# A change to a kernel

A Trainium2 kernel in raw Bass. Each change is traced through the code before it is run; then its result is given, and at the end why.

## The kernel

This version passes the check below. Parts that the changes do not touch are left out, as marked.

~~~python
from contextlib import ExitStack
import concourse.bass as bass
from concourse import mybir
F32 = mybir.dt.float32
F32R = mybir.dt.float32r
BF16 = mybir.dt.bfloat16
I32 = mybir.dt.int32
ALU = mybir.AluOpType
# ... lines 9 to 19 stand in the diff
    KT = 3
    KP = K // KT
    DT = D // 128
    FA = DC + 2
    FH = FA // 2
    E = lb_rows.shape[1]
    UNITS = down_t.shape[1]
    SHARED = UNITS - E
    BLOCK = GROUP * T
    NB = B // GROUP
    TURNS = NB - 5
# ... lines 31 to 36 stand in the diff
    CHUNK = gate_up_t.shape[1] // CHUNKS
    assert T * GROUP == BLOCK and KP * KT == K and LEAD + GROUP * TURNS + 5 <= B
# ... lines 39 to 42 left out
    with top:
        def sb(name, shape, dt=F32, where=top):
            return where.enter_context(nc.sbuf_tensor(name, shape, dt))
        def sem(name):
            return top.enter_context(nc.semaphore(name))
        X = sb("x_sb", [T, B, D])
        XNT = sb("xn_t_all", [128, DT, B * T])
# ... lines 50 to 60 stand in the diff
        sent = [sem(f"sent{j}") for j in range(GROUP)]
        slot_ready = sem("slot_ready")
        down_full = sem("down_full")
        def send(j):
# ... lines 65 to 69 left out
        with one:
            def s1(name, shape, dt=F32):
                return sb(name, shape, dt, one)
# ... lines 73 to 99 left out
            XNA = s1("x2_norm_all", [T, B, D])
# ... lines 101 to 117 left out
            SUM4 = s1("ahead_sum4", [T, GROUP, E, 4])
            SUM2 = s1("ahead_sum2", [T, GROUP, E, 2])
# ... lines 120 to 125 stand in the diff
            SS = s1("selected_scores", [T, GROUP, E])
# ... lines 127 to 152 left out
            cleared = sem("cleared")
# ... lines 154 to 190 left out
            base_ready = sem("base_ready")
            rows_ready = sem("rows_ready")
            choosing = sem("choosing")
            zeroed = sem("zeroed")
# ... lines 195 to 209 left out
            def need(eng, s, n, r, top_value, per=GROUP, apart=False):
                if isinstance(r, int):
                    n = min(n, top_value)
                    if n > 0:
                        eng.wait_ge(s, n)
                elif apart:
                    assert n > 0
                    eng.wait_ge(s, n + per * r)
                    eng.sem_inc(passed, 1)
                else:
                    assert n > 0
                    eng.wait_ge(s, n + per * r)
            def valid(b):
                return 0 <= b < B
            def steps(eng, step):
                for i in range(-5, LEAD):
                    step(i, 0)
                with eng.Fori(0, TURNS) as r:
                    for i in range(LEAD, LEAD + GROUP):
# ... lines 229 to 235 stand in the diff
                sp.dma_start(X[:, 0:GROUP, :], x_rows[:, 0:GROUP, :]).then_inc(x_first, 16)
                for j in range(4):
                    sp.dma_start(RAW[:, j, :, :], ctx_rows[:, j, :, :]).then_inc(raw_full[j], 16)
                two = lambda a: a.rearrange("(t p) n -> p t n", t=2)
                for dst, src in ((WQT[:, :, :], two(wq_t)), (WQ[:, :, :], two(wq)), (WKT[:, :, :], two(wk_t)),
# ... lines 241 to 252 stand in the diff
                    if valid(i + 5) and i + 5 >= GROUP:
                        b = i + 5
                        need(sp, ctx_ready, KT * (b - 3), r, KT * B, KT * GROUP)
                        sp.dma_start(RAW[:, b % 4, :, :], ctx_rows[:, b + GROUP * r, :, :])\
                            .then_inc(raw_full[b % 4], 16)
                    if isinstance(r, int) and 0 <= i + 2 < CHUNKS:
                        k = i + 2
                        if k >= 2:
                            sp.wait_ge(wlo_ready, k - 1)
                        sp.dma_start(STG[:, k % 2, :], gate_up_t[:, k * CHUNK:(k + 1) * CHUNK])\
                            .then_inc(stage_full[k % 2], 16)
                    if valid(i - 3):
                        b = i - 3
                        need(sp, xn_ready, b + 1, r, B)
                        sp.dma_start(XNA[:, b + GROUP * r, :], XN[:, b % 2, :]).then_inc(xna_full[b % 2], 16)
                    if valid(i - 11):
                        b = i - 11
                        need(sp, xna_full[b % 2], 16 * (b // 2 + 1), r, 16 * B // 2, 32, apart=True)
# ... lines 271 to 289 stand in the diff
                                        base=0, pattern=[[1, E], [-1, E]], channel_multiplier=0).then_inc(made, 1)
                nc.gpsimd.affine_select(out=P[:, 0, 0:T], in_=P[:, 0, 0:T], compare_op=ALU.is_gt, fill=0.0,
                                        base=0, pattern=[[1, T]], channel_multiplier=-1).then_inc(made, 1)
                pool.wait_ge(made, 4)
                pool.sem_inc(ranked, 1)
                def rank(s, r):
                    def then(k):
                        need(pool, ranking, 5 * s + k, r, 10 ** 6, 5)
                    need(pool, compared, 2 * s + 2, r, 2 * NB, 2)
                    nc.gpsimd.tensor_tensor(EQ[:, :, :, :], GE[:, :, :, :], GT[:, :, :, :], ALU.subtract)\
# ... lines 300 to 306 stand in the diff
                        .then_inc(ranking, 1)
                    then(3)
                    nc.gpsimd.tensor_tensor(SUM4[:, :, :, :], AHEAD[:, :, :, 0:4], AHEAD[:, :, :, 4:8], ALU.add)\
# ... lines 310 to 316 left out
                def step(i, r):
# ... lines 318 to 323 left out
                    if valid(i + 3):
# ... lines 325 to 327 left out
                        for t in range(KT):
                            nc.gpsimd.tensor_scalar(X2N[:, (i + 3) % 4, t, 0:DC], RAW[:, (i + 3) % 4, t, :],
                                                    RS[0:KP, j, t:t + 1], NM[0:KP, j, t:t + 1],
                                                    ALU.mult, ALU.add).then_inc(ctx_ready, 1)
                    if isinstance(r, int) and 0 <= i < CHUNKS:
                        pool.wait_ge(whi_ready, i + 1)
                        n = CHUNK // 128
                        nc.gpsimd.tensor_tensor(GUL[:, i * n:(i + 1) * n, :],
                                                STG[:, i % 2, :].rearrange("p (a b) -> p a b", b=128),
                                                GUH[:, i * n:(i + 1) * n, :].bitcast(F32),
                                                ALU.subtract).then_inc(wlo_ready, 1)
                    if i % 4 == 3 and 11 <= i < 11 + B:
                        rank((i - 11) // 4, r)
                    for first, js in ((14, (0, 1)), (15, (2,)), (16, (3,))):
# ... lines 342 to 348 stand in the diff
            @block.vector
            def _(dve):
# ... lines 351 to 359 left out
                def norms(i, r):
# ... lines 361 to 384 left out
                    if -4 <= i + 1 <= B + 2:
# ... lines 386 to 391 left out
                        nc.vector.tensor_scalar(VE[:, m, 4:5], MV[:, m, 4:5, 1], 1.0 + EPS, EPS * EPS, ALU.mult,
                                                ALU.add).then_inc(var_ready, 1)
                dve.sem_inc(off_ready, 1)
                dve.wait_ge(setup_full, 16 * N_SETUP)
                g2b = G2[:, :].unsqueeze(1).broadcast_to([128, DT, DC])
# ... lines 397 to 403 stand in the diff
                nc.vector.tensor_tensor(WVA[:, :, DC], tr_ps[:, 4:6], COL[:, 4, :], ALU.add).then_inc(aug_done, 1)
# ... lines 405 to 409 left out
                nc.vector.tensor_scalar(C[:, :], q_ps[0:FH, 0:2], SCALE, None, ALU.mult).then_inc(folded, 1)
                nc.vector.tensor_copy(VO[:, 0, :], ct_ps[0:FH, 0:D]).then_inc(vo_ready, 1)
                nc.vector.tensor_copy(VO[:, 1, :], o_ps[0:FH, 0:D]).then_inc(vo_ready, 1)
                dve.wait_ge(base_ready, 1)
# ... lines 414 to 425 left out
                def route(s, r):
# ... lines 427 to 430 left out
                    blk = bass.ds(s * GROUP + r * GROUP, GROUP)
# ... lines 432 to 447 left out
                def step(i, r):
# ... lines 449 to 477 left out
                    if valid(i - 2):
# ... lines 479 to 481 left out
                        nc.vector.scalar_tensor_tensor(out=X[:, b + GROUP * r, :], in0=o_ps[0:T, 0:D],
                                                       scalar=RL[:, b % 4:b % 4 + 1], in1=X[:, b + GROUP * r, :],
                                                       op0=ALU.mult, op1=ALU.add).then_inc(xmid_ready, 1)
# ... lines 485 to 489 left out
                    if i % 4 == 1 and 13 <= i < 13 + B:
                        s = (i - 13) // 4
# ... lines 492 to 514 stand in the diff
            @block.scalar
            def _(act):
                def step(i, r):
# ... lines 518 to 586 left out
            def _(pe):
# ... lines 588 to 616 left out
                def step(i, r):
# ... lines 618 to 718 left out
        two = ExitStack()
        with two:
            def s2(name, shape, dt=F32):
                return sb(name, shape, dt, two)
            PAIRS = NT // 2
            FIELD = 4
            GATE_UP = DT * 2 * 128
# ... lines 726 to 731 left out
            SG = s2("silu", [128, 2, BLOCK])
# ... lines 733 to 777 stand in the diff
            consts_full = sem("consts_full")
            tot_done = sem("tot_done")
            tot_ready = sem("tot_ready")
            mean_chain = sem("mean_chain")
# ... lines 782 to 789 stand in the diff
            xlo_ready = sem("xlo_ready")
# ... lines 791 to 798 left out
            tile_full = [sem(f"tile_full{j}") for j in range(4)]
# ... lines 800 to 806 left out
            thhi_ready = sem("tile_hidden_hi_ready")
# ... lines 808 to 814 stand in the diff
            stored = sem("stored")
            passed2 = sem("passed_a_wait2")
            def need(eng, s, n, r, per, apart=False):
                if isinstance(r, int):
                    if n > 0:
                        eng.wait_ge(s, n)
                else:
                    assert n > 0
                    eng.wait_ge(s, n + per * r)
# ... lines 824 to 830 stand in the diff
                with eng.Fori(0, turns) as r:
                    for i in range(first, first + 4):
                        step(i, r)
                for i in range(first + 4 * turns, PAIRS + DEPTH):
                    step(i, 0)
            def pair(p):
                return 0 <= p < PAIRS
            def blocks(eng, block_step):
# ... lines 839 to 842 left out
                for n in (NB - 2, NB - 1):
                    block_step(n, 0)
            block2 = two.enter_context(nc.Block())
# ... lines 846 to 858 stand in the diff
                        sp.dma_start(XT[:, p % 4, k, :], token_rows[bass.ds(row, TILE), :])\
                            .then_inc(tile_full[p % 4], 16)
# ... lines 861 to 903 stand in the diff
                    need(act, g_done, 2 * (n - 1), r, 4)
                    need(act, u_done, 2 * (n - 1), r, 4)
                    nc.scalar.activation(XSH[:, n % 2, :, :], XNT[:, :, bass.ds(n * BLOCK + 2 * BLOCK * r, BLOCK)],
                                         ACT.Copy).then_inc(xhi_ready, 1)
                def unit(n, u, r):
# ... lines 909 to 911 left out
                    nc.scalar.activation(SG[:, u, :], g_ps[:, u, 0:BLOCK], ACT.Silu).then_inc(silu_ready, 1)
# ... lines 913 to 920 left out
                def step(i, r):
                    if pair(i):
                        need(act, tt_done, i + 1, r, 4)
                        need(act, tg_done, i - 1, r, 4)
                        nc.scalar.activation(XTH[:, i % 2, :], d_ps[:, i % 2, :], ACT.Copy).then_inc(tthi_ready, 1)
                    if pair(i - 2):
                        p = i - 2
                        need(act, tht_done, p + 1, r, 4)
                        need(act, ty_done, p - 1, r, 4)
                        nc.scalar.activation(THH[:, p % 2, :], d_ps[:, 2 + p % 2, 0:2 * TILE], ACT.Copy)\
                            .then_inc(thhi_ready, 1)
                    if pair(i - 1):
                        p = i - 1
                        need(act, tg_done, p + 1, r, 4)
                        need(act, th_ready, p - 1, r, 4)
                        nc.scalar.activation(TSG[:, p % 2, :, :],
                                             g_ps[:, p % 2, :].rearrange("p (k g n) -> p k g n", k=2, g=2)[:, :, 0, :],
                                             ACT.Silu).then_inc(tsilu_ready, 1)
# ... lines 939 to 945 stand in the diff
                act.wait_ge(down_full, 16)
# ... lines 947 to 958 left out
            def _(dve):
# ... lines 960 to 975 left out
                def finish(n, r):
                    need(dve, d_done, SHARED * (n + 1), r, 4)
                    for j in range(GROUP):
# ... lines 979 to 992 stand in the diff
                    if n < NB - 1:
# ... lines 994 to 999 left out
                def step(i, r):
                    if pair(i):
                        need(dve, tthi_ready, i + 1, r, 4)
                        need(dve, tg_done, i - 1, r, 4)
                        nc.vector.tensor_tensor(XTL[:, i % 2, :], d_ps[:, i % 2, :], XTH[:, i % 2, :].bitcast(F32),
                                                ALU.subtract).then_inc(ttlo_ready, 1)
                    if pair(i - 2):
                        p = i - 2
                        need(dve, thhi_ready, p + 1, r, 4)
                        need(dve, ty_done, p - 1, r, 4)
                        nc.vector.tensor_tensor(THL[:, p % 2, :], d_ps[:, 2 + p % 2, 0:2 * TILE],
                                                THH[:, p % 2, :].bitcast(F32), ALU.subtract).then_inc(thlo_ready, 1)
                    if pair(i - 1):
                        p = i - 1
                        need(dve, tsilu_ready, p + 1, r, 4)
                        need(dve, tht_done, p - 1, r, 4)
# ... lines 1016 to 1021 stand in the diff
                                        AX.X, ALU.add).then_inc(tot_ready, 1)
                dve.wait_ge(tot_ready, 1)
                nc.vector.tensor_scalar(CNT[:, :], TOT[:, 1, :], 1.0, None, ALU.max).then_inc(mean_chain, 1)
# ... lines 1025 to 1027 left out
                nc.vector.tensor_tensor(WM[:, :], TOT[:, 0, :], INV[:, :], ALU.mult).then_inc(mean_ready, 1)
                for u in range(SHARED):
                    dve.wait_ge(dhi_ready, u + 1)
                    nc.vector.tensor_tensor(WDL[:, u, :], WD[:, u, :], WDH[:, u, :].bitcast(F32),
                                            ALU.subtract).then_inc(dlo_ready, 1)
# ... lines 1033 to 1049 stand in the diff
                dve.wait_ge(plan, 5)
                nc.vector.tensor_tensor(TE[:, :], TF[:, :], TC[:, :], ALU.add).then_inc(plan, 1)
                nc.vector.tensor_tensor(A1[:, :, :], tile, over_tiles(TF[:, :]), ALU.subtract).then_inc(plan, 1)
                dve.wait_ge(plan, 7)
                nc.vector.tensor_tensor(PAST[:, :, :], over_tiles(TE[:, :]), tile, ALU.is_le).then_inc(plan, 1)
                nc.vector.scalar_tensor_tensor(out=A2[:, :, :], in0=A1[:, :, :], scalar=float(TILE),
                                               in1=over_tiles(FL[:, :]), op0=ALU.mult, op1=ALU.min).then_inc(plan, 1)
                dve.wait_ge(plan, 9)
                nc.vector.tensor_reduce(TX[:, :], PAST[:, :, :], AX.X, ALU.add).then_inc(plan, 1)
                nc.vector.scalar_tensor_tensor(out=A1[:, :, :], in0=A2[:, :, :], scalar=0.0,
                                               in1=over_tiles(ER[:, :]), op0=ALU.max, op1=ALU.add).then_inc(plan, 1)
# ... lines 1061 to 1067 stand in the diff
                nc.vector.scalar_tensor_tensor(out=PK[:, :], in0=pairs[:, :, 1], scalar=float(1 << FIELD),
                                               in1=pairs[:, :, 0], op0=ALU.mult, op1=ALU.add).then_inc(plan, 1)
                dve.wait_ge(plan, 15)
                nc.vector.tensor_tensor(A2[:, :, :], A1[:, :, :], OH[:, :, :], ALU.mult).then_inc(plan, 1)
                dve.wait_ge(plan, 16)
                nc.vector.tensor_reduce(PAST[:, :, 0], A2[:, :, :], AX.X, ALU.add).then_inc(plan, 1)
                units = float(SHARED + (SHARED << FIELD))
# ... lines 1075 to 1080 stand in the diff
                nc.vector.scalar_tensor_tensor(out=TABF[:, 3:PAIRS + 3], in0=PK[:, :],
                                               scalar=float(GATE_UP << 2 * FIELD), in1=TABF[:, 3:PAIRS + 3],
# ... lines 1083 to 1088 stand in the diff
                    dve.wait_ge(dhi_ready, u + 1)
                    nc.vector.scalar_tensor_tensor(out=WDL[:, u, :], in0=WD[:, u, :],
# ... lines 1091 to 1126 stand in the diff
                add_returned(NB - 1, 1, 0)
            @block2.tensor
            def _(pe):
                def gate_up(n, u, r):
# ... lines 1131 to 1134 left out
                    for g, ps, free, done in ((0, g_ps, silu_ready, g_done), (1, u_ps, h_ready, u_done)):
                        need(pe, free, q - 1, r, 4)
                        k = 0
                        for kt in range(DT):
                            at = (u * DT + kt) * 2 + g
# ... lines 1140 to 1164 left out
                def step(i, r):
# ... lines 1166 to 1185 left out
                    if pair(i - 1):
# ... lines 1187 to 1190 left out
                        for k in range(2):
                            at = offset(table, k, GATE_UP)
# ... lines 1193 to 1201 left out
                    if pair(i - 3):
# ... lines 1203 to 1206 left out
                        for k in range(2):
                            at = offset(table, 2 + k, D)
# ... lines 1209 to 1220 left out
                down(0, 0, 0)
# ... lines 1222 to 1228 stand in the diff
                pe.wait_ge(ty_ready, PAIRS)
# ... lines 1230 to 1237 left out
def kernel(x, ctx_768, L0_xattn_ln1_g, L0_xattn_ln1_b, L0_xattn_ln2_g, L0_xattn_ln2_b, L0_xattn_Wq, L0_xattn_bq,
# ... lines 1239 to 1244 left out
    a = np.asarray
    T = x.shape[1]
# ... lines 1247 to 1253 stand in the diff
    up = np.concatenate([halves(L0_ffn_shared_up_w), a(L0_ffn_expert_up_w)])
    gate_up = np.stack([gate, up], axis=1).reshape(-1, 2, 128, 2, 128).transpose(4, 0, 3, 1, 2).reshape(128, -1)
    shared_down = a(L0_ffn_shared_down_w).T.reshape(2, 128, -1)
    down = np.concatenate([shared_down, a(L0_ffn_expert_down_w).transpose(0, 2, 1)]).transpose(1, 0, 2)
    ins = {
# ... lines 1259 to 1267 left out
        "lb_rows": np.broadcast_to(a(L0_ffn_lb_bias), (T, 8)),
# ... lines 1269 to 1274 stand in the diff
    for name, v in ins.items():
        v = np.ascontiguousarray(v)
# ... lines 1277 to 1284 stand in the diff
~~~

## The check

Each version is built for the chip and then run in the instruction-level simulator with its race detector on. The run must end, and the outputs must be finite and agree with the reference within bounds. A version can fail by a data race, a semaphore race, a deadlock, NaN or inf, wrong values, a read of memory that it has not written, or a refusal by the build. The simulator fills memory that was never written with NaN and refuses most reads of bytes that still belong to an earlier tile. The race detector takes semaphore waits and drains, with what follows from them, as order. Queue order serves between TensorE's matmuls and transposes, except in the row-tile case below; on another engine it does not order a compute instruction's write after an earlier compute instruction's read, whatever the distance. It also counts as data races, when nothing orders them, two engines on one PSUM bank and 32-partition quadrant, reads included; two matmuls from different row tiles of one tiling mode into one bank and quadrant; and two Pool instructions in which different Q7 cores both read or both write the same 16 partitions, the cores being counted from each operand's start partition. A wait on an engine's compute instruction covers its earlier compute instructions. Most reads of SBUF or PSUM bytes last written under another tensor's name are refused, padding included.

## Change 1, to the kernel above

~~~diff
--- before.py
+++ after.py
@@ -9,11 +9,13 @@
 ACT = mybir.ActivationFunctionType
 AX = mybir.AxisListType
 EPS = 1e-5
+NOWHERE = float(2 ** 20)
 GROUP = 4
 LEAD = 15
 TILE = 128
 def attention_and_experts(nc, x, ctx_in, wq_t, wq, wk_t, wk, wv_t, wv, wo, g2_rows, columns, b2_columns,
                           bo, gate_w_t, lb_rows, gate_up_t, down_t, region_rows, expert_ids, tile_ids, tile_starts,
+                          token_ids, row_ids,
                           expert_rows, token_rows, out):
     B, T, D = x.shape
     K, DC = ctx_in.shape[1:]
@@ -31,6 +33,7 @@
     R = B * T
     NT = tile_ids.shape[1]
     NK = tile_starts.shape[1]
+    SW = token_rows.shape[1]
     LAST = 42
     SCALE = float(D) ** -0.5
     CHUNKS = 8
@@ -50,11 +53,11 @@
         GUH = sb("gate_up_hi", [128, 2 * DT * UNITS, 128], F32R)
         GUL = sb("gate_up_lo", [128, 2 * DT * UNITS, 128], F32R)
         ROUTE = sb("route", [T, 2, B, E])
-        ROWS = sb("region_rows_all", [T, B, E])
         ID = sb("identity", [128, 128])
-        ER = sb("region_first", [T, E])
-        BEFORE = sb("before", [T, E, E])
-        SEND = sb("send", [128, GROUP, D])
+        ER = sb("region_first", [128, E])
+        BEFORE = sb("before", [128, E, E])
+        SEND = sb("send", [128, GROUP, SW])
+        TOKEN = sb("token_ids_sb", [T, B])
         SLOT = sb("send_rows", [T, GROUP, 2], I32)
         ONES = sb("ones", [T, 128])
         send_full = [sem(f"send_full{j}") for j in range(GROUP)]
@@ -120,6 +123,7 @@
             RK = s1("rank", [T, GROUP, E])
             SELB = s1("selected_bf", [T, GROUP, E], BF16)
             BASE = s1("region_next", [T, E])
+            ROWS = s1("region_rows_group", [T, GROUP, E])
             CH = s1("chosen_rows", [T, GROUP, E])
             CMAX = s1("chosen_max", [T, GROUP])
             CSUM = s1("chosen_sum", [T, GROUP])
@@ -229,7 +233,7 @@
                         step(i, r)
                 for i in range(LEAD + GROUP * TURNS, LAST):
                     step(i, 0)
-            N_SETUP = 13
+            N_SETUP = 14
             block = one.enter_context(nc.Block())
             @block.sync
             def _(sp):
@@ -241,12 +245,12 @@
                                  (WVT[:, :, :], two(wv_t)), (WK[:, :, :], two(wk)), (WV[:, :, :], two(wv)),
                                  (WO[:, :, :], two(wo)), (G2[:, :], g2_rows), (COL[:, :, :], columns),
                                  (B2C[:, :], b2_columns), (LBR[:, :], lb_rows), (GW[:, :, :], two(gate_w_t)),
-                                 (ER[:, :], region_rows)):
+                                 (ER[:, :], region_rows), (TOKEN[:, :], token_ids)):
                     sp.dma_start(dst, src).then_inc(setup_full, 16)
                 sp.dma_start(X[:, GROUP:B, :], x_rows[:, GROUP:B, :]).then_inc(x_rest, 16)
                 sp.wait_ge(vo_ready, 2)
                 sp.dma_start(VO[FH - 1:FH, 1, :], bo).then_inc(bo_full, 16)
-                sp.wait_ge(cleared, 4)
+                sp.wait_ge(cleared, 5)
                 for e in range(E):
                     sp.dma_start(token_rows[e * R:e * R + TILE, :], SEND[:, 0, :]).then_inc(zeroed, 16)
                 def step(i, r):
@@ -271,19 +275,22 @@
                         if b < GROUP and isinstance(r, int):
                             sp.wait_ge(zeroed, 16 * E)
                         need(sp, sent[b % 4], 32 * (b // 4), r, 10 ** 6, 32)
-                        sp.dma_start(SEND[0:T, b % 4, :], XNA[:, b + GROUP * r, :]).then_inc(send_full[b % 4], 16)
+                        sp.dma_start(SEND[0:T, b % 4, 0:D], XNA[:, b + GROUP * r, :]).then_inc(send_full[b % 4], 16)
                 steps(sp, step)
                 for i in range(LAST, B + 11):
                     step(i, 0)
                 sp.wait_ge(bo_full, 16)
+                for j in range(GROUP):
+                    sp.wait_ge(send_full[j], 16 * NB)
             @block.gpsimd
             def _(pool):
                 nc.gpsimd.memset(ID[:, :], 0.0).then_inc(cleared, 1)
                 nc.gpsimd.memset(BEFORE[:, :, :], 1.0).then_inc(cleared, 1)
-                nc.gpsimd.memset(SEND[:, 0, :], 0.0).then_inc(cleared, 1)
+                nc.gpsimd.memset(SEND[:, 0, 0:D], 0.0).then_inc(cleared, 1)
+                nc.gpsimd.memset(SEND[:, 0, D:SW], NOWHERE).then_inc(cleared, 1)
                 nc.gpsimd.memset(P[:, 0, 0:T], 1.0).then_inc(cleared, 1)
                 nc.gpsimd.memset(HALF[:, :], -0.5).then_inc(made, 1)
-                pool.wait_ge(cleared, 4)
+                pool.wait_ge(cleared, 5)
                 nc.gpsimd.affine_select(out=ID[:, :], in_=ID[:, :], compare_op=ALU.not_equal, fill=1.0, base=0,
                                         pattern=[[-1, 128]], channel_multiplier=1).then_inc(made, 1)
                 nc.gpsimd.affine_select(out=BEFORE[:, :, :], in_=BEFORE[:, :, :], compare_op=ALU.is_gt, fill=0.0,
@@ -300,7 +307,7 @@
                         .then_inc(ranking, 1)
                     then(1)
                     nc.gpsimd.tensor_tensor(EQB[:, :, :, :], EQ[:, :, :, :],
-                                            BEFORE[:, :, :].unsqueeze(1).broadcast_to([T, GROUP, E, E]),
+                                            BEFORE[0:T, :, :].unsqueeze(1).broadcast_to([T, GROUP, E, E]),
                                             ALU.mult).then_inc(ranking, 1)
                     then(2)
                     nc.gpsimd.tensor_tensor(AHEAD[:, :, :, :], GT[:, :, :, :], EQB[:, :, :, :], ALU.add)\
@@ -342,7 +349,7 @@
                         s = (i - first) // 4
                         if i % 4 == first % 4 and 0 <= s < NB - 1:
                             for j in js:
-                                need(pool, slot_ready, 2 * (s + 1), r, 2 * NB, 2, apart=True)
+                                need(pool, slot_ready, 4 * (s + 1), r, 4 * NB, 4, apart=True)
                                 need(pool, send_full[j], 16 * (s + 1), r, 16 * NB, 16, apart=True)
                                 send(j)
                 steps(pool, step)
@@ -397,7 +404,7 @@
                 nc.vector.tensor_tensor(WKA[:, :, 0:DC], WKT[:, :, :], g2b, ALU.mult).then_inc(aug_done, 1)
                 nc.vector.tensor_tensor(WVA[:, :, 0:DC], WVT[:, :, :], g2b, ALU.mult).then_inc(aug_done, 1)
                 nc.vector.tensor_scalar(G1S[:, :], COL[:, 0, :], SCALE, None, ALU.mult).then_inc(aug_done, 1)
-                nc.vector.tensor_copy(BASE[:, :], ER[:, :]).then_inc(base_ready, 1)
+                nc.vector.tensor_copy(BASE[:, :], ER[0:T, :]).then_inc(base_ready, 1)
                 dve.wait_ge(bias_done, 1)
                 nc.vector.tensor_tensor(TQ[:, :], tr_ps[:, 0:2], COL[:, 2, :], ALU.add).then_inc(aug_done, 1)
                 nc.vector.tensor_tensor(WKA[:, :, DC], tr_ps[:, 2:4], COL[:, 3, :], ALU.add).then_inc(aug_done, 1)
@@ -492,23 +499,27 @@
                         need(dve, off_done, s + 2, r, NB + 1, 1)
                         need(dve, off_ready, s + 1, r, NB + 1, 1)
                         blk = bass.ds(s * GROUP + r * GROUP, GROUP)
-                        nc.vector.tensor_tensor(ROWS[:, blk, :],
+                        nc.vector.tensor_tensor(ROWS[:, :, :],
                                                 q_ps[0:T, 0:GROUP * E].rearrange("p (a e) -> p a e", e=E),
                                                 BASE[:, :].unsqueeze(1).broadcast_to([T, GROUP, E]), ALU.add)\
                             .then_inc(rows_ready, 1)
                         need(dve, rows_ready, s + 1, r, NB, 1)
                         nc.vector.tensor_tensor(BASE[:, :], q_ps[0:T, GROUP * E:(GROUP + 1) * E], BASE[:, :], ALU.add)\
                             .then_inc(off_ready, 1)
-                        nc.vector.tensor_tensor(CH[:, :, :], ROWS[:, blk, :], ROUTE[:, 1, blk, :], ALU.mult)\
+                        nc.vector.tensor_tensor(CH[:, :, :], ROWS[:, :, :], ROUTE[:, 1, blk, :], ALU.mult)\
                             .then_inc(choosing, 1)
                         need(dve, choosing, 3 * s + 1, r, 10 ** 6, 3)
-                        need(dve, slot_ready, 2 * s, r, 2 * NB, 2)
+                        need(dve, slot_ready, 4 * s, r, 4 * NB, 4)
                         nc.vector.tensor_reduce(CMAX[:, :], CH[:, :, :], AX.X, ALU.max).then_inc(choosing, 1)
                         nc.vector.tensor_reduce(CSUM[:, :], CH[:, :, :], AX.X, ALU.add).then_inc(choosing, 1)
                         need(dve, choosing, 3 * s + 3, r, 10 ** 6, 3)
+                        if s == 0:
+                            dve.wait_ge(zeroed, 16 * E)
                         for j in range(GROUP):
                             need(dve, sent[j], 32 * s, r, 10 ** 6, 32)
                         nc.vector.tensor_copy(SLOT[:, :, 0], CMAX[:, :]).then_inc(slot_ready, 1)
+                        nc.vector.tensor_copy(SEND[0:T, :, D], TOKEN[:, blk]).then_inc(slot_ready, 1)
+                        nc.vector.tensor_copy(SEND[0:T, :, D + 1], CMAX[:, :]).then_inc(slot_ready, 1)
                         nc.vector.tensor_tensor(SLOT[:, :, 1], CSUM[:, :], CMAX[:, :], ALU.subtract)\
                             .then_inc(slot_ready, 1)
                 steps(dve, step)
@@ -733,45 +744,46 @@
             HF = s2("hidden", [128, 2, BLOCK])
             HH = s2("hidden_hi", [128, 2, BLOCK], F32R)
             HL = s2("hidden_lo", [128, 2, BLOCK], F32R)
-            XT = s2("tile_rows", [128, 4, 2, D])
             XTH = s2("tile_t_hi", [128, 2, 4 * TILE], F32R)
             XTL = s2("tile_t_lo", [128, 2, 4 * TILE], F32R)
-            TSG = s2("tile_silu", [TILE, 2, 2, TILE])
             TH = s2("tile_hidden", [TILE, 2, 2, TILE])
             THH = s2("tile_hidden_t_hi", [128, 2, 2 * TILE], F32R)
             THL = s2("tile_hidden_t_lo", [128, 2, 2 * TILE], F32R)
-            YO = s2("tile_out", [TILE, 2, 2, D])
-            YR = s2("returned", [T, GROUP, 2, D])
+            YR = s2("returned", [128, 2, 2, GROUP, D])
             TOT = s2("totals", [128, 2, E])
             CNT = s2("counts", [128, E])
             INV = s2("counts_inv", [128, E])
             WM = s2("mean_weight", [128, E])
-            EI = s2("expert_ids_sb", [T, E])
-            TI = s2("tile_ids_sb", [T, NT])
-            TS = s2("tile_starts_sb", [T, NK])
-            HAS = s2("has_tile", [T, E, NK])
-            TC = s2("tile_counts", [T, E])
-            TCB = s2("tile_counts_before", [T, E, E])
-            TF = s2("tile_first", [T, E])
-            TE = s2("tile_end", [T, E])
-            FL = s2("full_start", [T, E])
-            TX = s2("tile_expert", [T, NT])
-            TROW = s2("tile_row", [T, NT], I32)
-            PK = s2("pair_units", [T, PAIRS])
-            TABF = s2("tile_table_f", [T, PAIRS + 3])
-            TAB = s2("tile_table", [T, PAIRS + 3], I32)
-            LT = s2("last_tile_rows", [T, E])
-            SH = s2("last_tile_shift", [T, E])
-            FULL = s2("is_full", [T, E])
-            AD = s2("expert_offset", [T, E])
-            RMAX = s2("return_max", [T, B])
-            RSUM = s2("return_sum", [T, B])
-            BACK = s2("return_rows", [T, B, 2], I32)
-            BACKS = s2("return_rows_used", [T, 2, GROUP, 2], I32)
-            flat = YR[:, :, :, :].rearrange("p a k d -> p (a k d)")
-            PAST, A1, A2, OH = (flat[:, a * NT * E:(a + 1) * NT * E].rearrange("p (j e) -> p j e", e=E)
-                                for a in range(4))
-            RB = XT[0:T, 0, :, :].rearrange("p (w b) (c e) -> p w (b c) e", w=2, e=E)
+            EI = s2("expert_ids_sb", [128, E])
+            TI = s2("tile_ids_sb", [128, NT])
+            TS = s2("tile_starts_sb", [128, NK])
+            HAS = s2("has_tile", [128, E, NK])
+            TC = s2("tile_counts", [128, E])
+            TCB = s2("tile_counts_before", [128, E, E])
+            TF = s2("tile_first", [128, E])
+            TE = s2("tile_end", [128, E])
+            FL = s2("full_start", [128, E])
+            TX = s2("tile_expert", [128, NT])
+            TROW = s2("tile_row", [128, NT], I32)
+            PK = s2("pair_units", [128, PAIRS])
+            TABF = s2("tile_table_f", [128, PAIRS + 3])
+            TAB = s2("tile_table", [128, PAIRS + 3], I32)
+            ROWI = s2("row_ids_sb", [128, 1])
+            OVER = s2("tile_overlap", [128, NT])
+            ROWF = s2("tile_row_f", [128, NT])
+            SKIP = s2("tile_skip", [128, NT])
+            MINE = s2("tile_row_ids", [128, NT])
+            SECOND = s2("is_second", [128, 2, 2])
+            DESTF = s2("row_to_f", [128, 2, 2])
+            DEST = s2("row_to", [128, 4, 2], I32)
+            PAST = s2("past_expert", [128, NT, E])
+            flat = YR[:, :, :, :, :].rearrange("p n w a d -> p (n w a d)")
+            at_yo, at_sg = 8 * SW, 8 * SW + 4 * D
+            XT = flat[:, 0:at_yo].rearrange("p (s k d) -> p s k d", s=4, k=2)
+            YO = flat[:, at_yo:at_sg].rearrange("p (s k d) -> p s k d", s=2, k=2)
+            TSG = flat[:, at_sg:at_sg + 4 * TILE].rearrange("p (s k n) -> p s k n", s=2, k=2)
+            A1, A2, OH = (a.rearrange("p a b -> p (a b)")[:, 0:NT * E].rearrange("p (j e) -> p j e", e=E)
+                          for a in (SG[:, :, :], HF[:, :, :], TH[:, :, :, :].rearrange("p a b c -> p (a b) c")))
             g_ps = two.enter_context(nc.psum_tensor("g_ps", [128, 2, 512], F32))
             u_ps = two.enter_context(nc.psum_tensor("u_ps", [128, 2, 512], F32))
             d_ps = two.enter_context(nc.psum_tensor("d_ps", [128, GROUP, 512], F32))
@@ -782,8 +794,6 @@
             mean_ready = sem("mean_ready")
             plan = sem("plan")
             table_ready = sem("table_ready")
-            back_ready = sem("back_ready")
-            backs_ready = sem("backs_ready")
             dhi_ready = sem("dhi_ready")
             dlo_ready = sem("dlo_ready")
             xhi_ready = sem("xhi_ready")
@@ -808,7 +818,10 @@
             thlo_ready = sem("tile_hidden_lo_ready")
             ty_done = sem("tile_out_done")
             ty_ready = sem("tile_out_ready")
-            ty_stored = [sem(f"tile_out_stored{j}") for j in range(2)]
+            ty_sent = [sem(f"tile_out_sent{j}") for j in range(2)]
+            second_ready = sem("second_ready")
+            destf_ready = sem("destf_ready")
+            dest_ready = sem("dest_ready")
             returned = [sem(f"returned{j}") for j in range(2)]
             adding = sem("adding_returned")
             added = sem("added_returned")
@@ -824,7 +837,7 @@
                     if apart:
                         eng.sem_inc(passed2, 1)
             def tiles(eng, step):
-                first = 5
+                first = 6
                 turns = (PAIRS - 2 - first) // 4
                 for i in range(first):
                     step(i, 0)
@@ -846,13 +859,14 @@
             @block2.sync
             def _(sp):
                 sp.dma_start(WD[:, :, :], down_t).then_inc(down_full, 16)
-                for dst, src in ((EI, expert_ids), (TI, tile_ids), (TS, tile_starts)):
+                for dst, src in ((EI, expert_ids), (TI, tile_ids), (TS, tile_starts), (ROWI, row_ids)):
                     sp.dma_start(dst[:, :], src).then_inc(consts_full, 16)
                 for j in range(GROUP):
                     sp.wait_ge(sent[j], 32 * NB)
                 sp.wait_ge(table_ready, 1)
                 def load(p, r):
                     need(sp, tt_done, p - 3, r, 4, apart=True)
+                    need(sp, destf_ready, p - 3, r, 4, apart=True)
                     for k in range(2):
                         row = sp.value_load(TROW[0:1, bass.ds(2 * p + k + 8 * r, 1)], min_val=0,
                                             max_val=E * R - TILE)
@@ -861,43 +875,47 @@
                 def step(i, r):
                     if pair(i + 2):
                         load(i + 2, r)
-                    if pair(i - 4):
-                        p = i - 4
-                        need(sp, ty_ready, p + 1, r, 4, apart=True)
-                        sp.dma_start(expert_rows[bass.ds(2 * TILE * p + 8 * TILE * r, 2 * TILE), :]
-                                     .rearrange("(k p) d -> p k d", k=2), YO[:, p % 2, :, :])\
-                            .then_inc(ty_stored[p % 2], 16)
                 load(0, 0)
                 load(1, 0)
                 tiles(sp, step)
-                with sp.Fori(0, NB) as r:
-                    sp.wait_ge(added, 4 + 2 * r)
-                    rows = bass.ds(GROUP * r, GROUP)
+                for j in range(2):
+                    sp.wait_ge(ty_sent[j], 32 * PAIRS // 2)
+                back = expert_rows.rearrange("(w b t) d -> t w b d", w=2, t=T)
+                def fetch(n, r):
+                    need(sp, added, 2 * (n - 1), r, 4)
+                    for w in range(2):
+                        sp.dma_start(YR[0:T, n % 2, w, :, :], back[:, w, bass.ds(GROUP * n + 2 * GROUP * r, GROUP), :])\
+                            .then_inc(returned[n % 2], 16)
+                def store(n, r):
+                    need(sp, added, 2 * (n + 1), r, 4, apart=True)
+                    rows = bass.ds(GROUP * n + 2 * GROUP * r, GROUP)
                     sp.dma_start(out_rows[:, rows, :], X[:, rows, :]).then_inc(stored, 16)
+                fetch(0, 0)
+                fetch(1, 0)
+                with sp.Fori(0, (NB - 2) // 2) as r:
+                    for n in range(2):
+                        store(n, r)
+                        fetch(n + 2, r)
+                store(NB - 2, 0)
+                store(NB - 1, 0)
                 sp.wait_ge(stored, 16 * NB)
             @block2.gpsimd
             def _(pool):
-                pool.wait_ge(slot_ready, 2 * NB)
+                pool.wait_ge(slot_ready, 4 * NB)
                 for j in range(GROUP):
                     pool.wait_ge(send_full[j], 16 * NB)
                     send(j)
-                for j in range(2):
-                    pool.wait_ge(ty_stored[j], 16 * PAIRS // 2)
-                pool.wait_ge(back_ready, 2)
-                with pool.Fori(0, NB // 2) as r:
-                    for n in range(2):
-                        need(pool, added, 2 * n + 1, r, 4, apart=True)
-                        at = bass.ds(n * GROUP + 2 * GROUP * r, GROUP)
-                        nc.gpsimd.tensor_copy(BACKS[:, n, :, :], BACK[:, at, :]).then_inc(backs_ready, 1)
-                        need(pool, backs_ready, n + 1, r, 2, apart=True)
-                        for j in range(GROUP):
-                            if j % 2 == 0:
-                                need(pool, added, 2 * n + j // 2 + 1, r, 4, apart=True)
-                            for k in range(2):
-                                nc.gpsimd.indirect_dma_start(
-                                    YR[:, j, k, :], None, expert_rows,
-                                    bass.IndirectOffsetOnAxis(ap=BACKS[:, n, j, k:k + 1], axis=0),
-                                    bounds_check=NT * TILE - 1, oob_is_err=False).then_inc(returned[j // 2], 16)
+                def step(i, r):
+                    if pair(i - 4):
+                        p = i - 4
+                        need(pool, ty_ready, p + 1, r, 4, apart=True)
+                        need(pool, dest_ready, p + 1, r, 4, apart=True)
+                        for k in range(2):
+                            nc.gpsimd.indirect_dma_start(
+                                expert_rows, bass.IndirectOffsetOnAxis(ap=DEST[:, p % 4, k:k + 1], axis=0),
+                                YO[:, p % 2, k, :], None, bounds_check=2 * R - 1, oob_is_err=False)\
+                                .then_inc(ty_sent[p % 2], 16)
+                tiles(pool, step)
             @block2.scalar
             def _(act):
                 def halves(n, r):
@@ -939,7 +957,7 @@
                     if pair(i - 3):
                         p = i - 3
                         need(act, ty_done, p + 1, r, 4)
-                        need(act, ty_stored[p % 2], 16 * (p // 2), r, 32)
+                        need(act, ty_sent[p % 2], 32 * (p // 2), r, 64)
                         nc.scalar.activation(YO[:, p % 2, :, :].rearrange("p k d -> p (k d)"), u_ps[:, p % 2, :],
                                              ACT.Copy).then_inc(ty_ready, 1)
                 halves(0, 0)
@@ -979,14 +997,12 @@
                         row = GROUP * n + j + 2 * GROUP * r
                         nc.vector.tensor_tensor(X[:, row, :], d_ps[0:T, j, 0:D], X[:, row, :], ALU.add)\
                             .then_inc(fin_ready, 1)
-                def add_returned(n, half, r):
-                    rows = bass.ds(GROUP * n + 2 * half + 2 * GROUP * r, 2)
+                def add_returned(n, w, r):
+                    rows = bass.ds(GROUP * n + 2 * GROUP * r, GROUP)
                     need(dve, fin_ready, GROUP * (n + 1), r, 2 * GROUP)
-                    need(dve, returned[half], 64 * (n + 1), r, 128)
-                    nc.vector.tensor_tensor(X[:, rows, :], YR[:, 2 * half:2 * half + 2, 0, :], X[:, rows, :], ALU.add)\
-                        .then_inc(adding, 1)
-                    need(dve, adding, 2 * n + half + 1, r, 4)
-                    nc.vector.tensor_tensor(X[:, rows, :], YR[:, 2 * half:2 * half + 2, 1, :], X[:, rows, :], ALU.add)\
+                    need(dve, added, 2 * n + w, r, 4)
+                    need(dve, returned[n % 2], 32 * (n // 2 + 1), r, 32)
+                    nc.vector.tensor_tensor(X[:, rows, :], YR[0:T, n % 2, w, :, :], X[:, rows, :], ALU.add)\
                         .then_inc(added, 1)
                 def block_step(n, r):
                     unit(n, 0, r)
@@ -1016,6 +1032,25 @@
                         nc.vector.tensor_tensor(TH[:, p % 2, :, :],
                                                 g_ps[:, p % 2, :].rearrange("p (k g n) -> p k g n", k=2, g=2)[:, :, 1, :],
                                                 TSG[:, p % 2, :, :], ALU.mult).then_inc(th_ready, 1)
+                    if pair(i):
+                        at = bass.ds(2 * i + 8 * r, 2)
+                        need(dve, tile_full[i % 4], 32 * (i // 4 + 1), r, 32)
+                        need(dve, destf_ready, i - 1, r, 4)
+                        nc.vector.tensor_tensor(SECOND[:, i % 2, :], XT[:, i % 4, :, D + 1], MINE[:, at], ALU.is_gt)\
+                            .then_inc(second_ready, 1)
+                    if pair(i - 1):
+                        p = i - 1
+                        need(dve, second_ready, p + 1, r, 4)
+                        need(dve, dest_ready, p - 1, r, 4)
+                        nc.vector.scalar_tensor_tensor(out=DESTF[:, p % 2, :], in0=SECOND[:, p % 2, :],
+                                                       scalar=float(R), in1=XT[:, p % 4, :, D], op0=ALU.mult,
+                                                       op1=ALU.add).then_inc(destf_ready, 1)
+                    if pair(i - 2):
+                        p = i - 2
+                        need(dve, destf_ready, p + 1, r, 4)
+                        need(dve, ty_sent[p % 2], 32 * (p // 2 - 1), r, 64)
+                        nc.vector.tensor_tensor(DEST[:, p % 4, :], DESTF[:, p % 2, :],
+                                                SKIP[:, bass.ds(2 * p + 8 * r, 2)], ALU.add).then_inc(dest_ready, 1)
                 halves(0, 0)
                 dve.wait_ge(tot_done, 1)
                 nc.vector.tensor_reduce(TOT[:, :, :], d_ps[:, 0, :].rearrange("p (w b e) -> p w e b", w=2, e=E),
@@ -1033,17 +1068,17 @@
                 unit(0, 0, 0)
                 unit(0, 1, 0)
                 def over_tiles(a):
-                    return a.unsqueeze(1).broadcast_to([T, NT, E])
-                count = TOT[0:T, 1, :]
-                tile = TI[:, :].unsqueeze(2).broadcast_to([T, NT, E])
-                dve.wait_ge(consts_full, 48)
-                nc.vector.tensor_tensor(HAS[:, :, :], count.unsqueeze(2).broadcast_to([T, E, NK]),
-                                        TS[:, :].unsqueeze(1).broadcast_to([T, E, NK]), ALU.is_gt).then_inc(plan, 1)
+                    return a.unsqueeze(1).broadcast_to([128, NT, E])
+                count = TOT[:, 1, :]
+                tile = TI[:, :].unsqueeze(2).broadcast_to([128, NT, E])
+                dve.wait_ge(consts_full, 64)
+                nc.vector.tensor_tensor(HAS[:, :, :], count.unsqueeze(2).broadcast_to([128, E, NK]),
+                                        TS[:, :].unsqueeze(1).broadcast_to([128, E, NK]), ALU.is_gt).then_inc(plan, 1)
                 nc.vector.tensor_scalar(FL[:, :], count, -float(TILE), None, ALU.add).then_inc(plan, 1)
                 dve.wait_ge(plan, 2)
                 nc.vector.tensor_reduce(TC[:, :], HAS[:, :, :], AX.X, ALU.add).then_inc(plan, 1)
                 dve.wait_ge(plan, 3)
-                nc.vector.tensor_tensor(TCB[:, :, :], BEFORE[:, :, :], TC[:, :].unsqueeze(1).broadcast_to([T, E, E]),
+                nc.vector.tensor_tensor(TCB[:, :, :], BEFORE[:, :, :], TC[:, :].unsqueeze(1).broadcast_to([128, E, E]),
                                         ALU.mult).then_inc(plan, 1)
                 dve.wait_ge(plan, 4)
                 nc.vector.tensor_reduce(TF[:, :], TCB[:, :, :], AX.X, ALU.add).then_inc(plan, 1)
@@ -1061,7 +1096,7 @@
                 dve.wait_ge(plan, 11)
                 nc.vector.tensor_scalar(TX[:, :], TX[:, :], float(E - 1), None, ALU.min).then_inc(plan, 1)
                 dve.wait_ge(plan, 12)
-                nc.vector.tensor_tensor(OH[:, :, :], TX[:, :].unsqueeze(2).broadcast_to([T, NT, E]),
+                nc.vector.tensor_tensor(OH[:, :, :], TX[:, :].unsqueeze(2).broadcast_to([128, NT, E]),
                                         over_tiles(EI[:, :]), ALU.is_equal).then_inc(plan, 1)
                 nc.vector.memset(TABF[:, :], 0.0).then_inc(plan, 1)
                 pairs = TX[:, :].rearrange("p (i k) -> p i k", k=2)
@@ -1075,6 +1110,7 @@
                 nc.vector.tensor_scalar(PK[:, :], PK[:, :], units, None, ALU.add).then_inc(plan, 1)
                 dve.wait_ge(plan, 18)
                 nc.vector.tensor_copy(TROW[:, :], PAST[:, :, 0]).then_inc(table_ready, 1)
+                nc.vector.tensor_scalar(MINE[:, :], PAST[:, :, 0], ROWI[:, 0:1], None, ALU.add).then_inc(table_ready, 1)
                 nc.vector.tensor_scalar(TABF[:, 1:PAIRS + 1], PK[:, :], float(GATE_UP), None, ALU.mult)\
                     .then_inc(plan, 1)
                 dve.wait_ge(plan, 19)
@@ -1083,6 +1119,19 @@
                                                op0=ALU.mult, op1=ALU.add).then_inc(plan, 1)
                 dve.wait_ge(plan, 20)
                 nc.vector.tensor_copy(TAB[:, :], TABF[:, :]).then_inc(table_ready, 1)
+                nc.vector.tensor_tensor(A1[:, :, :], tile, over_tiles(TF[:, :]), ALU.subtract).then_inc(plan, 1)
+                dve.wait_ge(plan, 21)
+                nc.vector.scalar_tensor_tensor(out=A2[:, :, :], in0=A1[:, :, :], scalar=float(TILE),
+                                               in1=over_tiles(ER[:, :]), op0=ALU.mult, op1=ALU.add).then_inc(plan, 1)
+                dve.wait_ge(plan, 22)
+                nc.vector.tensor_tensor(A1[:, :, :], A2[:, :, :], OH[:, :, :], ALU.mult).then_inc(plan, 1)
+                dve.wait_ge(plan, 23)
+                nc.vector.tensor_reduce(ROWF[:, :], A1[:, :, :], AX.X, ALU.add).then_inc(plan, 1)
+                dve.wait_ge(plan, 24)
+                nc.vector.tensor_tensor(OVER[:, :], ROWF[:, :], PAST[:, :, 0], ALU.subtract).then_inc(plan, 1)
+                dve.wait_ge(plan, 25)
+                nc.vector.tensor_scalar(SKIP[:, :], OVER[:, :], ROWI[:, 0:1], NOWHERE, ALU.is_gt, ALU.mult)\
+                    .then_inc(plan, 1)
                 finish(0, 0)
                 for e in range(E):
                     u = SHARED + e
@@ -1091,36 +1140,9 @@
                                                    scalar=WM[:, e:e + 1], in1=WDH[:, u, :].bitcast(F32),
                                                    op0=ALU.mult, op1=ALU.subtract).then_inc(dlo_ready, 1)
                 halves(1, 0)
+                dve.wait_ge(table_ready, 3)
+                dve.wait_ge(plan, 26)
                 tiles(dve, step)
-                def over_rows(a):
-                    return a.unsqueeze(1).broadcast_to([T, B, E])
-                nc.vector.scalar_tensor_tensor(out=LT[:, :], in0=TC[:, :], scalar=float(TILE), in1=count,
-                                               op0=ALU.mult, op1=ALU.subtract).then_inc(plan, 1)
-                nc.vector.tensor_scalar(FULL[:, :], count, float(TILE), None, ALU.is_ge).then_inc(plan, 1)
-                nc.vector.scalar_tensor_tensor(out=AD[:, :], in0=TF[:, :], scalar=float(TILE), in1=ER[:, :],
-                                               op0=ALU.mult, op1=ALU.subtract).then_inc(plan, 1)
-                nc.vector.tensor_scalar(TE[:, :], TC[:, :], float(TILE), -float(TILE), ALU.mult, ALU.add)\
-                    .then_inc(plan, 1)
-                dve.wait_ge(plan, 24)
-                nc.vector.tensor_tensor(SH[:, :], LT[:, :], FULL[:, :], ALU.mult).then_inc(plan, 1)
-                nc.vector.tensor_tensor(TE[:, :], TE[:, :], ER[:, :], ALU.add).then_inc(plan, 1)
-                dve.wait_ge(plan, 26)
-                nc.vector.tensor_tensor(RB[:, 0, :, :], ROWS[:, :, :], over_rows(TE[:, :]), ALU.is_ge).then_inc(plan, 1)
-                dve.wait_ge(plan, 27)
-                nc.vector.tensor_tensor(RB[:, 1, :, :], RB[:, 0, :, :], over_rows(SH[:, :]), ALU.mult).then_inc(plan, 1)
-                dve.wait_ge(plan, 28)
-                nc.vector.tensor_tensor(RB[:, 0, :, :], RB[:, 1, :, :], ROWS[:, :, :], ALU.add).then_inc(plan, 1)
-                dve.wait_ge(plan, 29)
-                nc.vector.tensor_tensor(RB[:, 1, :, :], RB[:, 0, :, :], over_rows(AD[:, :]), ALU.add).then_inc(plan, 1)
-                dve.wait_ge(plan, 30)
-                nc.vector.tensor_tensor(RB[:, 0, :, :], RB[:, 1, :, :], ROUTE[:, 1, :, :], ALU.mult).then_inc(plan, 1)
-                dve.wait_ge(plan, 31)
-                nc.vector.tensor_reduce(RMAX[:, :], RB[:, 0, :, :], AX.X, ALU.max).then_inc(plan, 1)
-                nc.vector.tensor_reduce(RSUM[:, :], RB[:, 0, :, :], AX.X, ALU.add).then_inc(plan, 1)
-                dve.wait_ge(plan, 33)
-                nc.vector.tensor_copy(BACK[:, :, 0], RMAX[:, :]).then_inc(back_ready, 1)
-                nc.vector.tensor_tensor(BACK[:, :, 1], RSUM[:, :], RMAX[:, :], ALU.subtract).then_inc(back_ready, 1)
-                dve.sem_inc(added, 2)
                 blocks(dve, block_step)
                 finish(NB - 1, 0)
                 add_returned(NB - 1, 0, 0)
@@ -1222,7 +1244,7 @@
                 down(0, 1, 0)
                 pe.wait_ge(fin_ready, GROUP)
                 pe.wait_ge(h_ready, SHARED)
-                pe.wait_ge(table_ready, 2)
+                pe.wait_ge(table_ready, 3)
                 pe.wait_ge(dlo_ready, UNITS)
                 tiles(pe, step)
                 pe.wait_ge(th_ready, PAIRS)
@@ -1247,7 +1269,7 @@
     E = L0_ffn_lb_bias.shape[0]
     tokens = x.shape[0] * T
     tiles = 2 * tokens // 128 + E
-    rows = lambda v: np.broadcast_to(v.astype(np.float32), (T, v.shape[0]))
+    rows = lambda v: np.broadcast_to(v.astype(np.float32), (128, v.shape[0]))
     cols = lambda v: a(v).reshape(2, 128).T
     halves = lambda w: a(w).reshape(-1, 128, a(w).shape[-1])
     gate = np.concatenate([halves(L0_ffn_shared_gate_w), a(L0_ffn_expert_gate_w)])
@@ -1269,6 +1291,8 @@
         "gate_up_t": gate_up, "down_t": down,
         "region_rows": rows(np.arange(E) * tokens), "expert_ids": rows(np.arange(E)),
         "tile_ids": rows(np.arange(tiles)), "tile_starts": rows(np.arange(0, tokens, 128)),
+        "token_ids": np.arange(tokens).reshape(-1, T).T.astype(np.float32),
+        "row_ids": np.arange(128).reshape(128, 1).astype(np.float32),
     }
     nc = bacc.Bacc("TRN2", target_bir_lowering=False, num_devices=1)
     arrays, args = {}, {}
@@ -1277,8 +1301,8 @@
         arrays[f"in_{name}"] = v
         args[name] = nc.dram_tensor(f"in_{name}", v.shape, mybir.dt.from_np(v.dtype), kind="ExternalInput").ap()
     out = nc.dram_tensor("out_0", x.shape, F32, kind="ExternalOutput").ap()
-    token_rows = nc.dram_tensor("token_rows", [E * tokens, x.shape[2]], F32, kind="Internal").ap()
-    expert_rows = nc.dram_tensor("expert_rows", [tiles * 128, x.shape[2]], F32, kind="Internal").ap()
+    token_rows = nc.dram_tensor("token_rows", [E * tokens, x.shape[2] + 2], F32, kind="Internal").ap()
+    expert_rows = nc.dram_tensor("expert_rows", [2 * tokens, x.shape[2]], F32, kind="Internal").ap()
     attention_and_experts(nc, **args, expert_rows=expert_rows, token_rows=token_rows, out=out)
     r = run_bass_kernel_spmd(nc, [arrays], core_ids=[0])
     return r.results[0]["out_0"]
~~~

### Trace

1. Hunks in order.
- `NOWHERE = 2**20`; new inputs `token_ids`, `row_ids`; `SW` is the `token_rows` width, D+2.
- `ER`, `BEFORE` and the plan tensors grow to 128 partitions. `SEND` rows become SW wide, `TOKEN` is new, and `ROWS` shrinks to one group.
- `N_SETUP` 14, `cleared` 5, a second SEND memset, SEND DMA into `0:D`, and end waits on `send_full`.
- `slot_ready` counts 4 per group; DVE writes SEND columns D and D+1 after a `zeroed` wait.
- Phase two: `XT`, `YO`, `TSG` become parts of `YR`; `A1`, `A2`, `OH` lie in `SG`, `HF`, `TH`; `PAST` is a tensor.
- `ty_sent`, `second_ready`, `destf_ready`, `dest_ready` are new. `first` is 6. Pool scatters YO into `expert_rows`, SP fetches and stores, and DVE plans skips and destinations.
- The return-index plan and the `added` pre-increment go; `table_ready` reaches 3; DRAM shapes change.

2. Sizes. D is 256, so SW=258. The 512-column reduction with w=2, E=8 gives B=32 and NB=8. The old RB needs only B and E. T is not printed; T=64 fits the printed shapes and is used for numbers: BLOCK=256, R=2048, NT=40, PAIRS=20. NT*E=320 fits SG, HF and TH, each 512 floats. The YR row is 2*2*4*256=4096 floats. XT takes 0..2063, YO 2064..3087 and TSG 3088..3599, without overlap. Old XT+YO+TSG+YR held 22 KiB; new YR is 16 KiB and PAST adds 1280 bytes, so the space sum shrinks.

3. Can DVE overwrite SEND while zeroing DMAs read slot 0? `if s == 0: dve.wait_ge(zeroed, 16 * E)` runs at i=13, in the prologue because LEAD=15. SP issues the zeroing DMAs before its steps, so the wait is met. For s=1, `sent[j]` 32 protects the columns from group 0's sends. Pool waits for slot_ready 4, 8 and so on, which covers both SLOT and both SEND writes. The last group waits `4 * NB`. SP writes only `0:D`. `TOKEN` is the fourteenth setup DMA, already covered on DVE by `16 * N_SETUP`. The body of `send` is left out.

4. ROWS is single-buffered. Could group s+1 overwrite it before CH of group s reads it? DVE waits `choosing >= 3*s+1` in group s, which is CH's completion. Closed. CMAX is rewritten only after slot_ready 4*s, past the new column copy too.

5. Plan aliases. SG and HF are read by unit(0,1) on DVE, and queue order does not order a later write. A1 is written after `wait_ge(plan, 5)`, a wait on later DVE instructions, which covers the earlier reads. The ACT read of HF for the hidden high part is in left-out lines, so its ordering cannot be quoted. At the far end, ACT's next SG write comes in block 1, after its tile steps waited on `th_ready`; those DVE instructions follow `dve.wait_ge(plan, 26)`. TH's first tile write also follows that wait.
Added increments after 20: A1 21, A2 22, A1 23, ROWF 24, OVER 25, SKIP 26. Each input is waited for, and A1's overwrite at 23 follows A2's completion at 22. MINE reads PAST after plan 18. ROWI is under consts_full 64, four DMAs.

6. Skip arithmetic. Count 200 gives two tiles; the second starts at 72, unclamped 128. OVER=56, so p=0..55 are skipped: rows 72..127, done by tile one. An extra tile with t=2 has ROWF=256 and TROW=72, so OVER=184 skips all. Count 50: start 0, and rows 50..127 hold zeros and NOWHERE, so the destination is at least 2**20, beyond `2 * R - 1`. Count 0 of the last expert behaves the same; any other expert with count 0 gets no tile. A real row has D+1=CMAX. The larger-row copy gives `CMAX > MINE` false and goes to the token; the smaller gives true and goes to R+token. Thus every one of 2R rows is written exactly once, and no destination repeats within a DMA, as the Trainium skill's DMA page requires. Values stay under 2**24, exact in the fp32 DVE.

7. Tile counters. `load(p)` reuses XT slot p%4: tt_done p-3 and destf_ready p-3 both mean pair p-4 finished. SECOND(i) waits destf i-1, reader of i-2. DESTF(p) waits dest p-1. DEST has four slots: p=4 waits ty_sent[0] 32, both sends of pair 0. With first=6 the first loop trip has p=4, so `32*(p//2-1)` is 32, not the asserted-out 0. With 3 turns, i=6..17; load reaches pair 19. r adds 64 for two pairs of one parity, each two DMAs. Middle trip r=1, i=6 is pair 8 at p=4: 32+64=96, pairs 0,2,4 sent, correct. Final total 32*10=320 matches `32 * PAIRS // 2`.

8. May different DMAs meet ty_sent? Sends of pair p need ty_ready p+1, whose ACT write waited 32*(p//2), all earlier same-parity sends. So only one pair per semaphore is in flight and the DVE value is reached before the next issue. The two k DMAs are awaited only at their joint 32. No partial value is used.

9. Deadlock over tiles. ACT at step i needs sends of pair i-5; these need DVE's DEST from step i-3 and YO from ACT step i-2. SP at step i needs DESTF of pair i-2, issued by DVE at step i-1, while that step uses pairs loaded earlier. All edges go backwards. Pool's first block-two action is the last sends, as SP requires. DEPTH is not printed, but the old SP also used `pair(i - 4)`, with PAIRS stores awaited.

10. Fetch. fetch(1) covers floats 2048..4095: XT's tail, YO and TSG. SP first waits both ty_sent totals. The scatter follows dest_ready (DVE's XT reads) and ty_ready, behind ty_done, TH and the PE reads. So all old readers and writers are closed, and the DRAM data has landed at the full count. Slot reuse: fetch(2) waits added 2, both adds of block 0; the trip r=1, n=0 fetches 4 at added 6. `returned` 32*(n//2+1) counts two fetches, and a later fetch waits adds that already passed that value.

11. Does the new need in add_returned hit `assert n > 0`? `need(dve, added, 2 * n + w, r, 4)` is zero for n=0, w=0. It fails only if block 0's add lies inside the dynamic loop. Lines 839 to 842 are left out. Four lines before `(NB - 2, NB - 1)` fit a peeled block 1 and a loop over later ones; finish(0) is already peeled. This is not shown, and stays a residual risk. Afterwards w=1 waits for w=0's X write, block n waits 2n. Store waits 2(n+1) and the last is 16, so the removed pre-increment has no remaining user.

12. Operands. New DVE operations have [128,2] views starting at partition 0; SKIP's pointer is [128,1]. Pool touches SBUF only. PE's table wait 3 includes TAB; SP's 1 is TROW, issued first.

13. Weighing: no printed line yields a fault. The riskiest access is fetch(1) into bytes of YO and TSG, closed by `sp.wait_ge(ty_sent[j], 32 * PAIRS // 2)`. The remaining doubts are the omitted block loop and the HF readers. The forecast is a pass.

Verdict before the run: it passes the check (chance of passing: 80 in 100).

### Result

The version passed the check.

## Why change 1 passed

A near version failed with a data race:

~~~text
RaceCondition: Single-core race (core 0)
WRITE(expert_ids_sb) without proper synchronization with prior op READ(x2_norm_all) that updates send_full1 to 128, but this WRITE only waited on send_full1 >= 112. Both are SDMA packets (numbered per (queue, engine) ring, over the whole run, in the order their producers registered them): prior is packets on HWDGE queue of SP (qSPDynamicHW) engines 0,1,2,3,4,5,6,7,8,9,10,11,12,13,14,15 (#126 on engine 0); current is packets on HWDGE queue of SP (qSPDynamicHW) engines 0,1,2,3,4,5,6,7,8,9,10,11,12,13,14,15 (#130 on engine 0): the two DMAs spray these bytes over their engines differently (or the  [cut]
[cut]
~~~

From that version to this one:

~~~diff
--- before.py
+++ after.py
@@ -281,4 +281,6 @@
                     step(i, 0)
                 sp.wait_ge(bo_full, 16)
+                for j in range(GROUP):
+                    sp.wait_ge(send_full[j], 16 * NB)
             @block.gpsimd
             def _(pool):
~~~

The place that could most easily have broken is the hand-over of SBUF from phase one's tensors to phase two's. `XNA` (`x2_norm_all`) lives in the `one` stack. SP reads it in `sp.dma_start(SEND[0:T, b % 4, 0:D], XNA[...])`, which increments `send_full[b % 4]` by 16. Phase two then loads `EI` (`expert_ids_sb`) by another SP DMA.

The near version's message names exactly this pair: the `expert_ids_sb` write waited only for `send_full1 >= 112`, while the last read of slot 1 brings it to 128, that is `16 * NB` with NB=8. The bytes are reused under the new layout. Both DMAs sit on SP's queue, but the message, cut after an "or", gives as one reason that they spray these bytes over their engines differently, and the Trainium skill's DMA page says completion is not FIFO per issuing engine.

The added lines `for j in range(GROUP): sp.wait_ge(send_full[j], 16 * NB)` make SP wait for every such copy before the first block ends, so each `XNA` read has landed before SP issues phase two's loads. The rule that decides is the message's, backed by that page: queue order does not order a later DMA write after an earlier DMA read here, where the two may move the same bytes on different engines; the full semaphore count does.

On a chip. No chip run of this version is shown, and a pass in the simulator leaves that open.

The trace in hindsight. The forecast was right. The trace missed the deciding place: step 1 listed `end waits on send_full`, but no later step asked what they guard, and step 13 named fetch(1) as riskiest. Its reasons for `ty_sent`, the tile counters and SEND hold. Step 5 says correctly that queue order on DVE does not order a later write after an earlier read, but left the ACT read of `HF` open. Step 11 rested on a guess about the left-out block loop. The pass settles both doubts for the simulator: neither the assert nor a race occurred. Step 12 is too wide: the [128,2] views fit only the operations added to the tile steps, not the new plan operations or the `SEND` column copies.

To carry over. When a change re-lays tensors that share SBUF with an earlier phase, check for each DMA on SP's queue that reads or writes the old tensors that a full-count semaphore wait stands before the new phase's first DMA into those bytes, even on the same issuing queue, unless the old DMA only reads them and both DMAs move each of those bytes on the same ring.
